# A change to a kernel

A Trainium2 kernel in raw Bass. Each change is traced through the code before it is run; then its result is given, and at the end why.

## The inputs

From the reference program:

~~~python
kernel_name = 'mk_gnn_ffn_d4_gnn_r32_0f6aa9'
~~~

The reference program's inputs, by name, type and shape:

~~~text
x: float32 [3125, 256]
src: int32 [53125]
dst: int32 [53125]
edge_attr_64: float32 [53125, 64]
edge_type_8: int32 [53125]
L0_gnn_g0: float32 [256]
L0_gnn_b0: float32 [256]
L0_gnn_W1a: float32 [256, 256]
L0_gnn_b1a: float32 [256]
L0_gnn_g1: float32 [256]
L0_gnn_bt1: float32 [256]
L0_gnn_W1b: float32 [256, 256]
L0_gnn_b1b: float32 [256]
L0_gnn_W2a: float32 [256, 256]
L0_gnn_b2a: float32 [256]
L0_gnn_g2: float32 [256]
L0_gnn_bt2: float32 [256]
L0_gnn_W2b: float32 [256, 256]
L0_gnn_b2b: float32 [256]
L0_ffn_W_fx: float32 [256, 512]
L0_ffn_b_fx: float32 [512]
L0_ffn_W_x: float32 [256, 512]
L0_ffn_b_x: float32 [512]
L0_ffn_W_slice: float32 [64, 64]
L0_ffn_b_slice: float32 [64]
L0_ffn_W_q: float32 [64, 64]
L0_ffn_W_k: float32 [64, 64]
L0_ffn_W_v: float32 [64, 64]
L0_ffn_W_out: float32 [512, 256]
L0_ffn_b_out: float32 [256]
L0_ffn_temperature: float32 [1, 8, 1, 1]
L1_gnn_W: float32 [256, 256]
L1_gnn_att_src: float32 [4, 64]
L1_gnn_att_dst: float32 [4, 64]
L1_gnn_bias: float32 [256]
L1_gnn_lin_w: float32 [256, 256]
L1_gnn_lin_b: float32 [256]
L1_ffn_Wr: float32 [256, 8]
L1_ffn_br: float32 [8]
L1_ffn_ln_g: float32 [8, 256]
L1_ffn_ln_b: float32 [8, 256]
L1_ffn_W1: float32 [8, 256, 1024]
L1_ffn_b1: float32 [8, 1024]
L1_ffn_W2: float32 [8, 1024, 256]
L1_ffn_b2: float32 [8, 256]
L2_gnn_W1: float32 [256, 576]
L2_gnn_b1: float32 [256]
L2_gnn_W2: float32 [256, 256]
L2_gnn_b2: float32 [256]
L2_gnn_W_ih: float32 [768, 256]
L2_gnn_b_ih: float32 [768]
L2_gnn_W_hh: float32 [768, 256]
L2_gnn_b_hh: float32 [768]
L2_ffn_router_w: float32 [32, 256]
L2_ffn_router_b: float32 [32]
L2_ffn_W1: float32 [32, 256, 64]
L2_ffn_b1: float32 [32, 64]
L2_ffn_W2: float32 [32, 64, 256]
L2_ffn_b2: float32 [32, 256]
L3_gnn_basis: float32 [4, 256, 256]
L3_gnn_w_comp: float32 [8, 4]
L3_gnn_bias: float32 [256]
L3_ffn_router_w1: float32 [256, 128]
L3_ffn_router_b1: float32 [128]
L3_ffn_router_w2: float32 [128, 6]
L3_ffn_router_b2: float32 [6]
L3_ffn_expert_w1: float32 [6, 256, 256]
L3_ffn_expert_b1: float32 [6, 256]
L3_ffn_expert_w2: float32 [6, 256, 256]
L3_ffn_expert_b2: float32 [6, 256]
L3_ffn_expert_w3: float32 [6, 256, 256]
L3_ffn_expert_b3: float32 [6, 256]
~~~

## The kernel

This version passes the check below. Parts that the changes do not touch are left out, as marked.

~~~python
from contextlib import ExitStack
import numpy as np
import concourse.bass as bass
from concourse import mybir
ALU = mybir.AluOpType
ACT = mybir.ActivationFunctionType
F32 = mybir.dt.float32
BF16 = mybir.dt.bfloat16
F16 = mybir.dt.float16
I32 = mybir.dt.int32
U32 = mybir.dt.uint32
AX = mybir.AxisListType.X
P = 128
D = 256
KD = D // P
N = 3125
NT = -(-N // P)
NP = NT * P
# ... lines 19 to 23 left out
WT = -(-((E + NT * (P - 1)) // P) // Q) * Q
WP = WT + 1
U = 5
# ... lines 27 to 32 left out
QUADS = WT // Q
BLANK = 64
ROWS = 8192
# ... lines 36 to 45 left out
        self.eng, self.sem, self.base, self.k = eng, sem, 0, 0
    def at(self, base):
        self.base, self.k = base, 0
    def step(self, ins):
        ins.then_inc(self.sem, 1)
        self.k += 1
        self.eng.wait_ge(self.sem, self.base + self.k)
class Stage:
# ... lines 54 to 59 left out
    def sem(self, name):
        self.handles.append(self.nc.alloc_semaphore(f"{name}_{Stage.number}"))
        return self.handles[-1]
    def sems(self, name, n):
        return [self.sem(f"{name}{i}") for i in range(n)]
# ... lines 65 to 95 left out
def written_out(ring, *steps, total=QUADS):
    for q in range(-max(ahead for ahead, _ in steps), total):
        for ahead, step in steps:
            if 0 <= q + ahead < total:
                step(q + ahead, (q + ahead) % ring, (q + ahead) // ring)
def pipeline(eng, ring, *steps, total=QUADS):
    rounds = total // ring - 1
    def turn_of(q):
        for ahead, step in steps:
# ... lines 105 to 119 left out
def setup_memory(nc, ctx):
# ... lines 121 to 123 left out
    def sb(name, shape, dt=F32):
        return ctx.enter_context(nc.sbuf_tensor(name, shape, dt))
    m.X = sb("residual", [P, NT, D])
    m.XN = sb("normed", [P, NT, D])
    m.XT = sb("normed_T", [P, KD, NP])
# ... lines 129 to 131 left out
    m.WS = sb("work", [P, 7168])
    m.PS = ctx.enter_context(nc.psum_tensor("ps", [P, 8, 512], F32))
    m.ident = sb("ident", [P, P])
    m.identb = sb("identb", [P, P], BF16)
    m.iota = sb("iota", [P, P])
    m.upto = sb("upto", [P, P])
    m.before = sb("before", [P, P])
# ... lines 139 to 144 left out
    m.wiota = sb("wiota", [NT, WP])
    m.coef = sb("coef", [P, KD, 2])
    m.gate = sb("gate", [P, NT, 8])
    m.lo1 = sb("lo1", [P, WP])
    m.src1 = sb("src1", [P, WP], I32)
    m.rel1 = sb("rel1", [P, WP], I32)
    m.tn1 = sb("tn1", [1, WP], I32)
    m.tn2 = sb("tn2", [1, WP], I32)
    m.lo_e, m.oth_e = sb("lo_e", [P, ET]), sb("oth_e", [P, ET])
    edges = m.XN[:].rearrange("p t d -> p (t d)")
    m.slot, m.type_e, m.col_e, m.row_e, m.lo_d, m.oth_d = (edges[:, k * ET:(k + 1) * ET] for k in range(6))
    m.record = sb("record", [P, ET], I32)
# ... lines 157 to 162 stand in the diff
    m.iotah = sb("iotah", [P, WP], F16)
    m.zerow = sb("zerow", [P, WP + 1], BF16)
    m.AF = view(m.BIG, 0, NT * AW)
    m.keys = [edges[:, k * ET:(k + 1) * ET].bitcast(I32) for k in range(6, 9)]
# ... lines 167 to 171 left out
    m.rec2 = nc.dram_tensor("rec2", (P * WP, EA + 4), F32).ap()
    m.rows_in = nc.dram_tensor("rows_in", (ROWS + 2 * P, D), F32).ap()
    m.rows_out = nc.dram_tensor("rows_out", (ROWS, D), F32).ap()
    m.table = nc.dram_tensor("table", (NP, D), F32).ap()
    m.table_gat = nc.dram_tensor("table_gat", (NP, D + 10), F32).ap()
# ... lines 177 to 182 stand in the diff
    with Stage(nc) as st:
        pool_step = st.sem("pool_step")
        block = st.block()
        @block.sync
        def _(sp):
            for k in range(3):
                sp.dma_start(m.keys[k], columns[k]).then_inc(m.keys_loaded, 16)
        @block.scalar
        def _(act):
            act.dma_start(m.X[:], x.rearrange("(t p) d -> p t d", p=P)).then_inc(m.x_loaded, 16)
        @block.gpsimd
        def _(pool):
# ... lines 195 to 197 left out
            c.step(g.iota(m.iota[:], [[1, P]], base=0, channel_multiplier=0,
                          allow_small_or_imprecise_dtypes=True))
            c.step(g.iota(m.wiota[:], [[1, WP]], base=0, channel_multiplier=0,
                          allow_small_or_imprecise_dtypes=True))
# ... lines 202 to 204 left out
            c.step(g.iota(m.iotah[:], [[1, WP]], base=0, channel_multiplier=0,
                          allow_small_or_imprecise_dtypes=True))
            c.step(g.affine_select(out=m.real[:], in_=m.ones[:, 0:NT], compare_op=ALU.is_ge, fill=0.0,
                                   base=N - 1, pattern=[[-P, NT]], channel_multiplier=-1))
# ... lines 209 to 225 left out
def sort_slots(nc, m, by_source):
# ... lines 227 to 251 left out
    with Stage(nc) as st:
# ... lines 253 to 256 left out
        block = st.block()
# ... lines 258 to 272 left out
        def _(pool):
            nc.gpsimd.memset(pick[0:2 * LOW].rearrange("p b t -> p (b t)"), 0.0).then_inc(initial, 1)
            nc.gpsimd.memset(parts[0:2 * LOW], 0.0).then_inc(initial, 1)
            nc.gpsimd.memset(ones[0:NT, :], 1.0).then_inc(initial, 1)
            nc.gpsimd.iota(slot, [[0, ET]], base=WT * P, channel_multiplier=1,
                           allow_small_or_imprecise_dtypes=True).then_inc(initial, 1)
        @block.scalar
        def _(act):
            act.wait_ge(initial, 4)
            nc.scalar.mul(pick[0:NT], m.ident[0:NT, 0:NT].unsqueeze(2).to_broadcast([NT, NT, P]), 256.0)
            low = slice(LOW, LOW + NT)
            nc.scalar.copy(pick[low], m.ident[low, low].unsqueeze(2).to_broadcast([NT, NT, P])).then_inc(picked, 1)
# ... lines 285 to 351 left out
def place_edges(nc, m, attr):
    HALF = NP // 2
    R = SG
    with Stage(nc) as st:
        hot, stepped, edged, used, placed, dstep, dstep2 = (
            st.sem(s) for s in ("hot", "stepped", "edged", "used", "placed", "dstep", "dstep2"))
        filled, paired, scattered, returned = (st.sem(s) for s in ("filled", "paired", "scattered", "returned"))
# ... lines 359 to 377 left out
        back = view(m.BB, o + 2 * WT, WP, 2)
# ... lines 379 to 382 left out
        block = st.block()
        @block.scalar
        def _(act):
            act.wait_ge(edged, 1)
            for t in range(STRAIGHT, ET):
                if t >= STRAIGHT + R:
                    act.wait_ge(used, t - STRAIGHT - R + 1)
                nc.scalar.activation(wide[:, t % R, 0:WP], m.iotah[:, 0:WP], ACT.Sign, bias=edge[:, t:t + 1]
                                     ).then_inc(stepped, 1)
# ... lines 392 to 464 left out
def load_group(sp, attr, records, g, u, arrived, size=SG):
    sp.dma_start(records[:, u * size:(u + 1) * size, 0:EA],
                 attr.rearrange("(t p) c -> p t c", p=P)[:, bass.ds(g * size, size), :]).then_inc(arrived[u], 16)
def send_groups(nc, pool, m, records, groups, arrived, sent, filled, size=SG, after=None):
# ... lines 469 to 488 left out
    W = EA + 4
# ... lines 490 to 510 left out
def layernorm(nc, m, src, dst, dstT, picks=0, shared=True, ready=None):
    GROUPS = NT // U
# ... lines 513 to 516 left out
        (dstep, half, whole, vared, rooted, shifted, normed_v, normed_a, turned, evicted) = (st.sem(s) for s in names)
        came = st.sems("came", NT if picks else 0)
        stats, mv = view(m.WS, 0, NT, 6), view(m.WS, NT * 6, NT, 2)
        rstd, shift = (view(m.WS, NT * 8 + k * 32, 32)[:, 0:NT] for k in range(2))
        got = [dst, view(m.BB, 0, NT, D)]
        order = [g * U + s for g in range(GROUPS) for s in (*range(BY_ACT, U), *range(BY_ACT))]
        block = st.block()
        @block.gpsimd
        def _(pool):
            for t in range(NT):
                for k in range(picks):
                    nc.gpsimd.indirect_dma_start(got[k][:, t, :], None, m.results,
                                                 bass.IndirectOffsetOnAxis(ap=m.back[:, k, t:t + 1], axis=0)
                                                 ).then_inc(came[t], 16)
# ... lines 531 to 619 left out
        staged, turned, ps_used = (st.sem(s) for s in ("staged", "turned", "ps_used"))
        ring = view(m.WS, 0, U, D)
        block = st.block()
        if beside is not None:
            @block.sync
            def _(sp):
                beside(sp)
        @block.scalar
        def _(act):
            for i in range(NT // U):
                for s in range(U):
                    t = i * U + s
                    act.wait_ge(turned, t + 1)
                    nc.scalar.copy(ring[:, s, :], tile_at(src, t)).then_inc(staged, 1)
# ... lines 634 to 661 left out
        R = 8
# ... lines 663 to 667 left out
        block = st.block()
        @block.gpsimd
        def _(pool):
            for w in range(WT):
                if w >= RT:
                    pool.wait_ge(summed, w - RT + 1)
                nc.gpsimd.indirect_dma_start(rows[:, w % RT, :], None, table,
                                             bass.IndirectOffsetOnAxis(ap=index[:, w:w + 1], axis=0)
                                             ).then_inc(gathered[w % RT], 16)
# ... lines 677 to 714 left out
def linear_nodes(nc, m, srcT, weight, bias, width, finish, stores=None):
    BANKS = 8
    with Stage(nc) as st:
        loaded, made, biased, taken, stored = (st.sem(s) for s in ("loaded", "made", "biased", "taken", "stored"))
        w = view(m.WS, U * D, KD, width)
        b = m.WS[:, U * D + KD * width:U * D + (KD + 1) * width]
        total = view(m.WS, U * D + (KD + 1) * width, U, width)
        block = st.block()
        @block.sync
        def _(sp):
            sp.dma_start(w, weight.rearrange("(k p) n -> p k n", p=P)).then_inc(loaded, 16)
            if bias is not None:
                sp.dma_start(b, bias.unsqueeze(0).to_broadcast([P, width])).then_inc(loaded, 16)
            if stores is not None:
                sp.dma_start(m.table.rearrange("(t p) d -> p t d", p=P), stores[:]).then_inc(stored, 16)
                sp.wait_ge(stored, 16)
        @block.gpsimd
        def _(pool):
            if stores is not None:
                nc.gpsimd.memset(m.AGG[:], 0.0)
# ... lines 735 to 765 left out
        block = st.block()
        @block.sync
        def _(sp):
            sp.dma_start(gb[:, 0, :], gamma).then_inc(loaded, 16)
            sp.dma_start(gb[:, 1, :], beta).then_inc(loaded, 16)
# ... lines 771 to 788 left out
        def _(act):
            act.wait_ge(vared, 1)
            nc.scalar.activation(std, std, ACT.Sqrt).then_inc(rooted, 1)
def normalise_nodes(nc, m, zT, dst, table):
    with Stage(nc) as st:
        scaled, turned, taken, stored = (st.sem(s) for s in ("scaled", "turned", "taken", "stored"))
        ring = view(m.WS, 0, U, KD, P)
        rows = table.rearrange("(t p) d -> p t d", p=P)
        block = st.block()
        @block.sync
        def _(sp):
            for t in range(0, NT, U):
                sp.wait_ge(taken, t + U)
                sp.dma_start(rows[:, t:t + U, :], dst[:, t:t + U, :]).then_inc(stored, 16)
            sp.wait_ge(stored, 16 * (NT // U))
        @block.gpsimd
        def _(pool):
            for t in range(NT):
                pool.wait_ge(taken, t + 1)
                nc.gpsimd.tensor_copy(m.AGG[:, t, 0:D], dst[:, t, :])
# ... lines 809 to 827 left out
        def _(dve):
            for t in range(NT):
                dve.wait_ge(turned, t + 1)
                nc.vector.tensor_copy(dst[:, t, :], m.PS[:, t % U, 0:D]).then_inc(taken, 1)
# ... lines 832 to 844 left out
        block = st.block()
        @block.sync
        def _(sp):
            sp.dma_start(w, weight.rearrange("(k p) n -> p k n", p=P)).then_inc(loaded, 16)
            sp.dma_start(b, bias).then_inc(loaded, 16)
            sp.dma_start(gb[:, 0, :], gamma).then_inc(loaded, 16)
            sp.dma_start(gb[:, 1, :], beta).then_inc(loaded, 16)
# ... lines 852 to 894 left out
        loaded, scaled, made, biased, taken, stored = (st.sem(s) for s in ("loaded", "scaled", "made", "biased", "taken",
                                                                           "stored"))
# ... lines 897 to 899 left out
        total = view(m.WS, U * D + (KD + 1) * D, U, D)
        block = st.block()
# ... lines 902 to 912 left out
        def _(pool):
            if table is not None:
                for t in range(NT):
                    pool.wait_ge(taken, t + 1)
                    nc.gpsimd.tensor_copy(m.AGG[:, t, 0:D], m.XN[:, t, :])
# ... lines 918 to 954 left out
    layernorm(nc, m, m.X, m.XN, m.XT, ready=m.x_loaded)
# ... lines 956 to 963 left out
def slice_attention(nc, m, a):
    H, C, QG = 8, 64, 64
# ... lines 966 to 992 left out
        block = st.block()
        LOADS = 8 + 5
        @block.gpsimd
        def _(pool):
            for w in (w_sl, w_q, w_k, w_v):
                nc.gpsimd.memset(w, 0.0).then_inc(zeroed, 1)
# ... lines 999 to 1036 left out
        filled = st.sem("filled")
# ... lines 1038 to 1050 left out
        block = st.block()
# ... lines 1052 to 1064 left out
        def _(pool):
            for s in range(U):
                ins = nc.gpsimd.memset(fx[:, s, :, FW - 1], 1.0)
            ins.then_inc(oned, 1)
            send_groups(nc, pool, m, records, range(PLACED, BESIDE), arrived, sent, filled)
# ... lines 1070 to 1171 left out
        block = st.block()
        @block.gpsimd
        def _(pool):
            nc.gpsimd.memset(tok, 0.0).then_inc(zeroed, 1)
            nc.gpsimd.memset(att, 0.0).then_inc(zeroed, 1)
# ... lines 1177 to 1218 left out
        def _(act):
            act.wait_ge(copied, 4)
            for h in halves:
                nc.scalar.activation(att[h, :, h], att[h, :, h], ACT.Exp, scale=SCALE).then_inc(expd, 1)
# ... lines 1223 to 1254 left out
        staged, turned, copied, made, biased, taken = (st.sem(s) for s in names)
        filled = st.sem("filled")
# ... lines 1257 to 1260 left out
        total = view(m.WS, 2 * U * HW, U, D)
        block = st.block()
        @block.sync
        def _(sp):
            for n in range(EARLY - BESIDE):
                if n >= 2:
                    sp.wait_ge(sent[n % 2], n // 2 * 16 * SG)
                load_group(sp, a["edge_attr_64"], records, BESIDE + n, n % 2, arrived)
            for u in range(2):
                sp.wait_ge(sent[u], len(range(u, EARLY - BESIDE, 2)) * 16 * SG)
        @block.gpsimd
        def _(pool):
            send_groups(nc, pool, m, records, range(BESIDE, EARLY), arrived, sent, filled)
        @block.scalar
        def _(act):
            for i in range(NT // U):
                for s in range(U):
                    t = i * U + s
                    act.wait_ge(turned, t + 1)
                    nc.scalar.copy(ring[:, s, :], weights[:, bass.ds(t, 1), :].rearrange("p o d -> p (o d)")
                                   ).then_inc(staged, 1)
# ... lines 1282 to 1322 left out
def graph_attention(nc, m, a):
    H, C = 4, 64
# ... lines 1325 to 1334 left out
        stored = st.sems("stored", U)
# ... lines 1336 to 1343 left out
        block = st.block()
# ... lines 1345 to 1357 left out
        def _(act):
            for t in range(NT):
                act.wait_ge(made, t + 1)
                if t >= U:
                    act.wait_ge(stored[t % U], t // U * 16)
                nc.scalar.copy(row[:, t % U, 0:D], m.PS[:, t % BANKS, 0:D]).then_inc(copied, 1)
# ... lines 1364 to 1407 left out
    with Stage(nc) as st:
        names = ("packed", "turned", "spaced", "apart", "made", "topped", "bested", "initial", "dstep", "pstep")
        packed, turned, spaced, apart, made, topped, bested, initial, dstep, pstep = (st.sem(s) for s in names)
        R, RS, RR, RP = 8, 4, 6, 3
        KP = Q * 3 * H
        MASK = float(2.0 ** 100)
        gathered, stored = st.sems("gathered", RR * Q), st.sems("stored", RR)
# ... lines 1415 to 1430 left out
        block = st.block()
# ... lines 1432 to 1434 left out
            def store(j, u, r):
                g, n = j % RR, j // RR
                for s in range(Q):
                    sp.wait_ge(gathered[g * Q + s], n * 16 + 16)
                sp.dma_start(to[:, j * Q:(j + 1) * Q, :], rows[:, g * Q:(g + 1) * Q, :]).then_inc(stored[g], 16)
# ... lines 1440 to 1550 left out
    with Stage(nc) as st:
# ... lines 1552 to 1555 left out
        R, RT = 8, 4
        came = st.sems("came", R)
# ... lines 1558 to 1563 left out
        block = st.block()
        @block.sync
        def _(sp):
            sp.dma_start(m.AGG[:, :, 0:RW], m.table_gat.rearrange("(t p) c -> p t c", p=P)[:, :, 0:RW]
                         ).then_inc(selfed, 16)
            held = m.edge_rows.rearrange("(p w) c -> p w c", p=P)
# ... lines 1570 to 1682 left out
        block = st.block()
        @block.sync
        def _(sp):
            sp.dma_start(bias, a["L1_gnn_bias"].unsqueeze(0).to_broadcast([P, D])).then_inc(loaded, 16)
# ... lines 1687 to 1696 left out
    def finish(t, ps):
        at = tile_at(m.X, t)
# ... lines 1699 to 1703 left out
def route(nc, m, ne, picks, size, tiles, keep=False):
    C = picks * NT
# ... lines 1706 to 1708 left out
    with Stage(nc) as st:
        filled, dstep, hot, summed, passed = (st.sem(s) for s in ("filled", "dstep", "hot", "summed", "passed"))
# ... lines 1711 to 1716 left out
        which, away, slot, trash = (take(C, picks, NT) for _ in range(4))
        pad = take(NT)
        total, before, first, count = (take(ne) for _ in range(4))
# ... lines 1720 to 1727 left out
        block = st.block()
        if keep:
            @block.sync
            def _(sp):
                sp.dma_start(m.table.rearrange("(t p) d -> p t d", p=P), m.XN[:]).then_inc(m.kept, 16)
        @block.gpsimd
        def _(pool):
            nc.gpsimd.memset(ones, 1.0).then_inc(filled, 1)
            nc.gpsimd.iota(trash, [[P, picks], [0, NT]], base=tiles * size, channel_multiplier=1,
                           allow_small_or_imprecise_dtypes=True).then_inc(filled, 1)
        @block.tensor
        def _(pe):
            pe.wait_ge(hot, 1)
            for k, (a, b) in enumerate(chunks):
                nc.tensor.matmul(m.PS[:, 2 * k, 0:(b - a) * C], m.onesb[:], oh[:, a * C:b * C], start=True, stop=True)
                nc.tensor.matmul(m.PS[:, 2 * k + 1, 0:(b - a) * C], m.notafterb[:], oh[:, a * C:b * C], start=True,
                                 stop=True).then_inc(summed, 1)
        @block.vector
        def _(dve):
# ... lines 1747 to 1751 left out
            v.tensor_tensor(every, flat.unsqueeze(1).to_broadcast([P, ne, C]),
                            m.iota[:, 0:ne].unsqueeze(2).to_broadcast([P, ne, C]), ALU.is_equal).then_inc(hot, 1)
            dve.wait_ge(filled, 2)
# ... lines 1755 to 1771 left out
            c.step(v.tensor_tensor(first, first, count, ALU.subtract))
            c.step(v.scalar_tensor_tensor(before, first, float(size), before, ALU.mult, ALU.subtract))
# ... lines 1774 to 1777 left out
            c.step(v.tensor_copy(m.back[:, 0:picks, :], slot))
            c.step(v.tensor_tensor(slot, slot, away, ALU.add))
            c.step(v.tensor_copy(m.forth[:, 0:picks, :], slot))
            c.step(v.tensor_tensor(shown[0:1], m.iota[0:1, 0:64].unsqueeze(1).to_broadcast([1, ne, 64]),
# ... lines 1782 to 1788 stand in the diff
        names = ("numbered", "dstep", "high", "low", "scaled", "listed", "passed")
        numbered, dstep, high, low, scaled, listed, passed = (st.sem(s) for s in names)
        spare = m.XT[:].rearrange("p k n -> p (k n)")
        at_low = view(spare, 0, C * P // 2).bitcast(BF16).rearrange("p (c n) -> p c n", n=P)
        at_high = view(spare, C * P // 2, C * columns).bitcast(BF16).rearrange("p (k c w) -> p k c w", k=2, c=C)
        by_tile = at_high[:, 0].rearrange("p (k t) w -> p k t w", k=picks)
# ... lines 1795 to 1804 stand in the diff
        def _(dve):
            v, c = nc.vector, Chain(dve, dstep)
            v.tensor_scalar(lo_i, slots, 127, None, ALU.bitwise_and)
            c.step(v.tensor_scalar(hi_i, slots, 7, None, ALU.arith_shift_right))
            v.tensor_copy(hi, hi_i)
            c.step(v.tensor_copy(lo, lo_i))
            v.tensor_tensor(at_high[:, 0], m.iota[:, 0:columns].unsqueeze(1).to_broadcast([P, C, columns]),
                            bcast(hi, [P, C, columns]), ALU.is_equal).then_inc(high, 1)
            for n in range(CHUNKS):
                mine = slice(n * C // CHUNKS, (n + 1) * C // CHUNKS)
# ... lines 1815 to 1821 stand in the diff
            act.wait_ge(high, 1)
# ... lines 1823 to 1829 stand in the diff
            pe.wait_ge(scaled, 1)
            for i in range(C):
                if i % (C // CHUNKS) == 0:
                    pe.wait_ge(low, i // (C // CHUNKS) + 1)
                mm = nc.tensor.matmul(m.PS[:, 0, 0:2 * columns], at_low[:, i, :], at_high[:, :, i, :], start=(i == 0),
                                      stop=(i == C - 1))
            mm.then_inc(listed, 1)
def send_rows(nc, m, picks, beside=None):
    with Stage(nc) as st:
        sent, loaded = st.sem("sent"), st.sem("loaded")
        block = st.block()
        if beside is not None:
            @block.sync
            def _(sp):
                sp.wait_ge(loaded, 16 * beside(sp, loaded))
        @block.gpsimd
        def _(pool):
            for k in range(picks):
                for t in range(NT):
                    nc.gpsimd.indirect_dma_start(m.rows_in, bass.IndirectOffsetOnAxis(ap=m.forth[:, k, t:t + 1], axis=0),
                                                 m.XN[:, t, :], None).then_inc(sent, 16)
            pool.wait_ge(sent, 16 * picks * NT)
def send_and_mix(nc, m, a, beside):
# ... lines 1853 to 1858 left out
    with Stage(nc) as st:
        sent, came, loaded, masked, mixed, made, taken = (
            st.sem(s) for s in ("sent", "came", "loaded", "masked", "mixed", "made", "taken"))
        block = st.block()
        @block.sync
        def _(sp):
            for i in range(IL):
                sp.dma_start(comp[i * NB:(i + 1) * NB, :], a["L3_gnn_w_comp"]).then_inc(loaded, 16)
            sp.dma_start(basis, a["L3_gnn_basis"].rearrange("b i d -> (b i) d").rearrange("(q p) d -> p q d", p=IL * NB)
                         ).then_inc(loaded, 16)
            sp.wait_ge(came, 16 * beside(sp, came))
        @block.gpsimd
        def _(pool):
# ... lines 1872 to 1875 left out
            g.affine_select(out=mv, in_=mv, compare_op=ALU.is_ge, fill=0.0, base=0, pattern=[[-NB, IL], [0, NR]],
                            channel_multiplier=1).then_inc(masked, 1)
            pool.wait_ge(masked, 2)
            g.affine_select(out=mv, in_=mv, compare_op=ALU.is_ge, fill=0.0, base=NB - 1,
                            pattern=[[NB, IL], [0, NR]], channel_multiplier=-1).then_inc(masked, 1)
            for t in range(NT):
                g.indirect_dma_start(m.rows_in, bass.IndirectOffsetOnAxis(ap=m.forth[:, 0, t:t + 1], axis=0),
                                     m.XN[:, t, :], None).then_inc(sent, 16)
# ... lines 1884 to 1895 left out
        def _(pe):
            pe.wait_ge(mixed, 1)
            for q in range(NR * KD):
# ... lines 1899 to 1923 stand in the diff
                v.scalar_tensor_tensor(at, got[1][:, t, :], m.gate[:, t, 5:6], at, ALU.mult, ALU.add
# ... lines 1925 to 1934 stand in the diff
    W = (2 * N + NE * (P - 1)) // P
    HALF = SG // 2
    assert W % RING == 0 and 2 * EARLY + W == ET // HALF
    layernorm(nc, m, m.X, m.XN, m.XT)
# ... lines 1939 to 1944 left out
    route(nc, m, NE, 2, P, W, keep=True)
    list_rows(nc, m, 2, W)
    with Stage(nc) as st:
        names = ("turned", "shaped", "made", "active", "done", "ready", "smalls")
        turned, shaped, made, active, done, ready, smalls = (st.sem(s) for s in names)
        R = RING
        filled = st.sem("filled")
        arrived, sent = st.sems("arrived", R), st.sems("sent", R)
        came, came1, stored = (st.sems(s, R) for s in ("came", "came1", "stored"))
# ... lines 1954 to 1963 left out
        xs, ys = ([view(m.WS, o + (k * R + q) * D, D) for q in range(R)] for k in range(2))
        xT = [view(m.WS, o + (2 * R + q) * D, KD, P) for q in range(2)]
        block = st.block()
        w1d = a["L1_ffn_W1"].rearrange("e (k p) h -> e p k h", p=P)
        m.results = m.rows_out[0:W * P]
        rout = m.results.rearrange("(w p) d -> w p d", p=P)
        @block.sync
        def _(sp):
            sp.dma_start(ln_g, a["L1_ffn_ln_g"].rearrange("p (e k) -> p e k", k=KD)).then_inc(smalls, 16)
            sp.dma_start(ln_b, a["L1_ffn_ln_b"].rearrange("p (e k) -> p e k", k=KD)).then_inc(smalls, 16)
            sp.dma_start(b1, a["L1_ffn_b1"].rearrange("p (e k) -> p e k", k=KH)).then_inc(smalls, 16)
            sp.dma_start(b2, a["L1_ffn_b2"].rearrange("e d -> (e d)").unsqueeze(0).to_broadcast([P, NE * D])
                         ).then_inc(smalls, 16)
            def load_w1(d, u, r):
                e = expert_of(nc, sp, m, d, NE)
                sp.wait_ge(made, KH * d + KH)
                sp.dma_start(w1[u], w1d[bass.ds(e, 1)].rearrange("o p k h -> (o p) k h")).then_inc(came1[u], 16)
            def store(d, u, r):
                sp.wait_ge(ready, d + 3)
                sp.dma_start(rout[bass.ds(d, 1)].rearrange("o p d -> (o p) d"), ys[u]).then_inc(stored[u], 16)
# ... lines 1984 to 1993 left out
        def _(pool):
            pool.wait_ge(m.kept, 16)
            def gather(d):
                if d >= R:
                    pool.wait_ge(turned, d + 1)
                nc.gpsimd.indirect_dma_start(xs[d % R], None, m.table,
                                             bass.IndirectOffsetOnAxis(ap=m.list[:, d:d + 1], axis=0)
                                             ).then_inc(came[d % R], 16)
# ... lines 2002 to 2055 left out
        def _(dve):
            v = nc.vector
            def shape(d, u, r):
# ... lines 2059 to 2066 left out
            def finish(d, u, r):
# ... lines 2068 to 2083 left out
        loaded, made, shown, turned, dstep, differed, expd, passed, vared, rooted, shifted = (st.sem(s) for s in names)
# ... lines 2085 to 2088 left out
        W = 8
# ... lines 2090 to 2095 left out
        total = view(m.WS, 1500 + 7 * NT * W + 64, 32)[:, 0:NT]
        block = st.block()
        @block.sync
        def _(sp):
            sp.dma_start(w, weight.rearrange("(k p) n -> p k n", p=P)).then_inc(loaded, 16)
            sp.dma_start(b, bias.unsqueeze(1)).then_inc(loaded, 16)
            if beside is not None:
                beside(sp)
# ... lines 2104 to 2119 left out
        def _(pe):
            make_logits(nc, pe, m, srcT, KX, w, flat, ne, W, loaded, made, shown, turned)
        @block.gpsimd
        def _(pool):
            if again:
                pool.wait_ge(shifted, 1)
                for t in range(BY_ACT, NT):
                    nc.gpsimd.tensor_scalar(m.XN[:, t, :], m.XN[:, t, :], rstd[:, t:t + 1], shift[:, t:t + 1],
                                            ALU.mult, ALU.add)
# ... lines 2129 to 2180 left out
    GROUPS = NT // U
# ... lines 2182 to 2191 left out
        came = st.sems("came", NT)
# ... lines 2193 to 2201 left out
        got = [m.XN, view(m.BB, 0, NT, D)]
        block = st.block()
# ... lines 2204 to 2220 left out
        def _(pool):
            for t in range(NT):
                for k in range(2):
                    nc.gpsimd.indirect_dma_start(got[k][:, t, :], None, m.results,
                                                 bass.IndirectOffsetOnAxis(ap=m.back[:, k, t:t + 1], axis=0)
                                                 ).then_inc(came[t], 16)
            nc.gpsimd.memset(m.AGG[:], 0.0)
# ... lines 2228 to 2343 left out
def edge_update(nc, m, a):
# ... lines 2345 to 2349 left out
    with Stage(nc) as st:
        names = ("loaded", "oned", "indexed", "hot", "turned", "tcopied", "made", "mixed", "active", "summed",
                 "added")
        loaded, oned, indexed, hot, turned, tcopied, made, mixed, active, summed, added = (
            st.sem(s) for s in names)
        R, RS = 8, 4
        gathered, came = st.sems("gathered", RS * Q), st.sems("came", R)
        rows = view(m.WS, 0, RS * Q, CW)
        blanked = st.sem("blanked")
# ... lines 2359 to 2369 left out
        block = st.block()
# ... lines 2371 to 2499 left out
        block = st.block()
# ... lines 2501 to 2567 left out
def one_expert(nc, m, a):
    NE, HD = 32, 64
    W = (N + NE * (P - 1)) // P
# ... lines 2571 to 2573 left out
        loaded, made, shown, turned, dstep, passed = (st.sem(s) for s in names)
# ... lines 2575 to 2582 left out
        block = st.block()
        @block.sync
        def _(sp):
            sp.dma_start(wr, a["L2_ffn_router_w"].rearrange("(k p) n -> p k n", p=P)).then_inc(loaded, 16)
            sp.dma_start(br, a["L2_ffn_router_b"].unsqueeze(1)).then_inc(loaded, 16)
        @block.scalar
        def _(act):
            show_logits(nc, act, m, flat, br, NE, loaded, made, shown)
        @block.tensor
        def _(pe):
            make_logits(nc, pe, m, m.XT, KD, wr, flat, NE, NE, loaded, made, shown, turned)
# ... lines 2594 to 2624 left out
    with Stage(nc) as st:
        names = ("turned", "shaped", "copied", "made", "active", "done", "ready", "oned", "biased")
        turned, shaped, copied, made, active, done, ready, oned, biased = (st.sem(s) for s in names)
        R = 8
        WARM = 48
        came, stored = st.sems("came", R), st.sems("stored", R)
# ... lines 2631 to 2637 left out
        ys = [view(m.WS, o + q * D, D) for q in range(4)]
# ... lines 2639 to 2641 left out
        m.results = m.rows_out[0:W * P]
        rout = m.results.rearrange("(w p) d -> w p d", p=P)
        block = st.block()
        @block.sync
        def _(sp):
# ... lines 2647 to 2649 left out
            def store(d, u, r):
                sp.wait_ge(ready, d + 3)
                sp.dma_start(rout[bass.ds(d, 1)].rearrange("o p d -> (o p) d"), ys[u % 4]).then_inc(stored[u], 16)
# ... lines 2653 to 2708 left out
        def _(dve):
            v = nc.vector
            def shape(d, u, r):
# ... lines 2712 to 2714 left out
            def finish(d, u, r):
# ... lines 2716 to 2725 left out
def relations(nc, m, a):
    NR = 8
    layernorm(nc, m, m.X, m.XN, m.XT, picks=1, shared=False)
    w = view(m.AF, 0, KD * NR * D).rearrange("p (k r d) -> p k r d", k=KD, r=NR)
    with Stage(nc) as st:
        staged, made, taken_a, taken_v = (st.sem(s) for s in ("staged", "made", "taken_a", "taken_v"))
        stored = st.sems("stored", U)
# ... lines 2733 to 2735 left out
        block = st.block()
# ... lines 2737 to 2765 left out
        def _(act):
# ... lines 2767 to 2769 left out
            for i in range(NT // U):
                for s in range(U):
                    t = i * U + s
                    act.wait_ge(made, 2 * t + 2)
                    nc.scalar.copy(ring[:, s, :, :], m.XT[:, :, bass.ds(t * P, P)]).then_inc(staged, 1)
# ... lines 2775 to 2789 left out
        block = st.block()
        @block.vector
        def _(dve):
            nc.vector.memset(m.AGG[:], 0.0)
# ... lines 2794 to 2797 left out
        block = st.block()
        @block.sync
        def _(sp):
            sp.dma_start(bias, a["L3_gnn_bias"].unsqueeze(0).to_broadcast([P, D])).then_inc(loaded, 16)
        @block.vector
        def _(dve):
            c = Chain(dve, dstep)
            dve.wait_ge(loaded, 16)
            c.step(nc.vector.tensor_tensor(m.XN[:], m.AGG[:, :, 0:D], bias.unsqueeze(1).to_broadcast([P, NT, D]),
                                           ALU.add))
            c.step(nc.vector.scalar_tensor_tensor(m.X[:], m.XN[:], 0.0, m.X[:], ALU.max, ALU.add))
def deep_experts(nc, m, a, out):
    NE, HR = 6, 128
    layernorm(nc, m, m.X, m.XN, m.XT)
    routed = view(m.BB, 0, 1, NP)
    with Stage(nc) as st:
# ... lines 2814 to 2816 left out
        block = st.block()
        @block.sync
        def _(sp):
            sp.dma_start(w, a["L3_ffn_router_w1"].rearrange("(k p) n -> p k n", p=P)).then_inc(loaded, 16)
            sp.dma_start(b, a["L3_ffn_router_b1"]).then_inc(loaded, 16)
        @block.tensor
        def _(pe):
            pe.wait_ge(loaded, 32)
            for i in range(NP // CH // 2):
                for u in range(2):
                    n = i * 2 + u
                    pe.wait_ge(taken, n + 1)
                    for k in range(KD):
                        mm = nc.tensor.matmul(m.PS[:, u, 0:CH], w[:, k, :], m.XT[:, k, bass.ds(n * CH, CH)],
# ... lines 2831 to 2833 left out
        def _(act):
            act.sem_inc(taken, 2)
            act.wait_ge(loaded, 32)
            for i in range(NP // CH // 2):
                for u in range(2):
                    n = i * 2 + u
                    act.wait_ge(made, n + 1)
                    nc.scalar.activation(routed[:, 0, bass.ds(n * CH, CH)], m.PS[:, u, 0:CH], ACT.Relu, bias=b
# ... lines 2842 to 2848 stand in the diff
        S2 = 2 * P
        W = (2 * N + NE * (S2 - 1)) // S2
        R, RX = 6, 3
        camex, came1, came2, came3, stored = (st.sems(s, R) for s in ("camex", "came1", "came2", "came3", "stored"))
        w = [[view(m.BB, (2 * k + q) * KD * D, KD, D) for q in range(2)] for k in range(3)]
        o = 6 * KD * D
        h1, h2 = ([view(m.BB, o + (2 * k + q) * KD * S2, KD, S2) for q in range(2)] for k in range(2))
        b1, b2 = view(m.AF, 0, NE, KD), view(m.AF, 16, NE, KD)
        b3 = m.AF[:, 32:32 + NE * D]
# ... lines 2858 to 2865 stand in the diff
        def _(sp):
            sp.dma_start(b1, a["L3_ffn_expert_b1"].rearrange("p (e k) -> p e k", k=KD)).then_inc(smalls, 16)
            sp.dma_start(b2, a["L3_ffn_expert_b2"].rearrange("p (e k) -> p e k", k=KD)).then_inc(smalls, 16)
            sp.dma_start(b3, a["L3_ffn_expert_b3"].rearrange("e d -> (e d)").unsqueeze(0).to_broadcast([P, NE * D])
                         ).then_inc(smalls, 16)
            def load_w(layer, used, came):
                def step(d, u, r):
                    e = expert_of(nc, sp, m, d, NE)
                    sp.wait_ge(used, d + 1)
# ... lines 2875 to 2890 stand in the diff
                for s in range(2):
                    c = 2 * d + s
# ... lines 2893 to 2898 stand in the diff
            def turn_in(d, u, r):
                pe.wait_ge(camex[u], 32 * r + 32)
                pe.wait_ge(shaped, d + 1)
                for k in range(KD):
                    for s in range(2):
                        mm = te.transpose(m.PS[:, u % 2, k * S2 + s * P:k * S2 + (s + 1) * P],
                                          xs[u % RX][:, s, k * P:(k + 1) * P], m.ident[:])
                mm.then_inc(turned, 1)
            def layer(n, src, ready_in, came, free, made):
                def step(d, u, r):
                    pe.wait_ge(ready_in, d + 3)
                    pe.wait_ge(came[u], 16 * r + 16)
# ... lines 2911 to 2918 left out
            def last(d, u, r):
                pe.wait_ge(active2, d + 3)
                pe.wait_ge(came3[u], 16 * r + 16)
                pe.wait_ge(ready, d + 1)
# ... lines 2923 to 2926 left out
                mm.then_inc(done, 1)
            pe.sem_inc(turned, RX)
            for sem in (made1, made2, done):
# ... lines 2930 to 2933 left out
        def _(act):
# ... lines 2935 to 2945 left out
            for sem in (active1, active2):
                act.sem_inc(sem, 2)
            act.wait_ge(smalls, 48)
            pipeline(act, R, (1, relu(0, h1, b1, made1, made2, active1)), (0, relu(1, h2, b2, made2, done, active2)),
                     total=W)
        @block.vector
        def _(dve):
            v = nc.vector
            def shape(d, u, r):
                dve.wait_ge(turned, d + RX + 1)
                dve.wait_ge(made1, d + 1)
                v.tensor_copy(xT[u % 2].rearrange("p k n -> p (k n)"), m.PS[:, u % 2, :]).then_inc(shaped, 1)
# ... lines 2958 to 2974 stand in the diff
    pe.wait_ge(loaded, 32)
    done = 0
    for n in range(chunks + 1):
# ... lines 2978 to 3038 left out
    ins = {k[3:]: nc.dram_tensor(k, a.shape, mybir.dt.from_np(a.dtype), kind="ExternalInput").ap()
           for k, a in arrays.items()}
# ... lines 3041 to 3044 left out
~~~

## The check

Each version is built for the chip and then run in the instruction-level simulator with its race detector on. The run must end, and the outputs must be finite and agree with the reference within bounds. A version can fail by a data race, a semaphore race, a deadlock, NaN or inf, wrong values, a read of memory that it has not written, or a refusal by the build. The simulator fills memory that was never written with NaN and refuses most reads of bytes that still belong to an earlier tile.

## Change 1, to the kernel above

~~~diff
--- before.py
+++ after.py
@@ -157,6 +157,7 @@
     m.forth, m.back = sb("forth", [P, 2, NT], I32), sb("back", [P, 2, NT], I32)
     m.expert = sb("expert", [1, 64], I32)
     m.list = sb("list", [P, 64], I32)
+    m.home = sb("home", [P, 64], I32)
     m.onesb = sb("onesb", [P, P], BF16)
     m.notafterb = sb("notafterb", [P, P], BF16)
     m.beforeb = sb("beforeb", [P, P], BF16)
@@ -177,6 +178,7 @@
     m.edge_rows = nc.dram_tensor("edge_rows", (P * WT, D + 10), F32).ap()
     m.second_ih = nc.dram_tensor("second_ih", (P, KD + 1, 3 * D), F32).ap()
     m.placed = nc.dram_tensor("placed", (P * WP, 2), F32).ap()
+    m.by_pick = nc.dram_tensor("by_pick", (2 * NP + P * 64, D), F32).ap()
     m.table_rel = nc.dram_tensor("table_rel", (8 * NP, D), F32).ap()
     return m
 def constants(nc, m, x, columns):
@@ -1782,7 +1784,7 @@
                                    first[0:1].unsqueeze(2).to_broadcast([1, ne, 64]), ALU.is_ge))
             c.step(v.reduce_sum(expertf[0:1], shown[0:1].rearrange("p e w -> p w e"), AX))
             c.step(v.tensor_scalar(m.expert[:], expertf[0:1], 1.0, None, ALU.subtract))
-def list_rows(nc, m, picks, columns):
+def list_rows(nc, m, picks, columns, homes=False):
     C = picks * NT
     CHUNKS = 5
     with Stage(nc) as st:
@@ -1795,10 +1797,13 @@
         lo_i, hi_i = (view(m.WS, k * 64, C).bitcast(I32) for k in range(2))
         lo, hi = (view(m.WS, 128 + k * 64, C) for k in range(2))
         number, part = m.WS[:, 256:257], m.WS[:, 320:320 + columns]
+        home, other, empty, away = (m.WS[:, 384 + k * 64:384 + k * 64 + columns] for k in range(4))
         slots = m.forth[:, 0:picks, :].rearrange("p k t -> p (k t)")
         block = st.block()
         @block.gpsimd
         def _(pool):
+            nc.gpsimd.iota(away, [[P, columns]], base=2 * NP + P, channel_multiplier=1,
+                           allow_small_or_imprecise_dtypes=True)
             nc.gpsimd.iota(number, [[0, 1]], base=0, channel_multiplier=1, allow_small_or_imprecise_dtypes=True
                            ).then_inc(numbered, 1)
         @block.vector
@@ -1815,7 +1820,16 @@
                 one_hot_rows(v, m, at_low[:, mine, :], lo[:, mine]).then_inc(low, 1)
             dve.wait_ge(listed, 1)
             c.step(v.tensor_copy(part, m.PS[:, 0, columns:2 * columns]))
-            v.scalar_tensor_tensor(m.list[:, 0:columns], m.PS[:, 0, 0:columns], float(P), part, ALU.mult, ALU.add)
+            if not homes:
+                v.scalar_tensor_tensor(m.list[:, 0:columns], m.PS[:, 0, 0:columns], float(P), part, ALU.mult, ALU.add)
+                return
+            c.step(v.scalar_tensor_tensor(home, m.PS[:, 0, 0:columns], float(P), part, ALU.mult, ALU.add))
+            dve.wait_ge(numbered, 1)
+            c.step(v.scalar_tensor_tensor(empty, home, float(P), away, ALU.is_lt, ALU.mult))
+            v.scalar_tensor_tensor(m.home[:, 0:columns], home, float(P), empty, ALU.subtract, ALU.add)
+            c.step(v.tensor_scalar(other, home, float(P + NP), float(NP), ALU.is_ge, ALU.mult))
+            c.step(v.scalar_tensor_tensor(other, home, float(P), other, ALU.subtract, ALU.subtract))
+            v.tensor_scalar(m.list[:, 0:columns], other, 0.0, None, ALU.max)
         @block.scalar
         def _(act):
             act.wait_ge(numbered, 1)
@@ -1823,7 +1837,11 @@
             nc.scalar.mul(at_high[:, 1], at_high[:, 0], number).then_inc(passed, 1)
             act.wait_ge(passed, 1)
             for t in range(NT):
-                ins = nc.scalar.mul(by_tile[:, :, t, :], by_tile[:, :, t, :], float(t))
+                if homes:
+                    for k in range(picks):
+                        ins = nc.scalar.mul(by_tile[:, k, t, :], by_tile[:, k, t, :], float(k * NT + t + 1))
+                else:
+                    ins = nc.scalar.mul(by_tile[:, :, t, :], by_tile[:, :, t, :], float(t))
             ins.then_inc(scaled, 1)
         @block.tensor
         def _(pe):
@@ -1899,25 +1917,27 @@
                 if q >= 4:
                     pe.wait_ge(taken, q - 3)
                 nc.tensor.matmul(m.PS[:, q % 4, 0:D], mixer, basis[:, q, :], start=True, stop=True).then_inc(made, 1)
-def fetch_rows(nc, m, picks, out):
-    with Stage(nc) as st:
-        came, half, whole, stored = st.sems("came", NT), st.sem("half"), st.sem("whole"), st.sem("stored")
-        XTf = m.XT[:].rearrange("p k n -> p (k n)")
-        got = [m.XN, XTf.rearrange("p (t d) -> p t d", d=D)]
+def add_picks(nc, m, out):
+    GROUPS = NT // U
+    with Stage(nc) as st:
+        came = [st.sems(f"came{k}_", GROUPS) for k in range(2)]
+        half, whole, stored = st.sem("half"), st.sem("whole"), st.sem("stored")
+        got = [m.XN[:], m.XT[:].rearrange("p k n -> p (k n)").rearrange("p (t d) -> p t d", d=D)]
+        held = [m.by_pick[k * NP:(k + 1) * NP].rearrange("(t p) d -> p t d", p=P) for k in range(2)]
         rows = out.rearrange("(t p) d -> p t d", p=P)
         block = st.block()
-        @block.gpsimd
-        def _(pool):
-            for t in range(NT):
-                for k in range(picks):
-                    nc.gpsimd.indirect_dma_start(got[k][:, t, :], None, m.results,
-                                                 bass.IndirectOffsetOnAxis(ap=m.back[:, k, t:t + 1], axis=0)
-                                                 ).then_inc(came[t], 16)
+        @block.scalar
+        def _(act):
+            for g in range(GROUPS):
+                at = slice(g * U, g * U + U)
+                act.dma_start(got[1][:, at, :], held[1][:, at, :]).then_inc(came[1][g], 16)
         @block.vector
         def _(dve):
             v = nc.vector
             for t in range(NT):
-                dve.wait_ge(came[t], 16 * picks)
+                if t % U == 0:
+                    dve.wait_ge(came[0][t // U], 16)
+                    dve.wait_ge(came[1][t // U], 16)
                 at = m.X[:, t, :]
                 v.scalar_tensor_tensor(at, got[0][:, t, :], m.gate[:, t, 4:5], at, ALU.mult, ALU.add).then_inc(half, 1)
                 dve.wait_ge(half, t + 1)
@@ -1925,10 +1945,13 @@
                                        ).then_inc(whole, 1)
         @block.sync
         def _(sp):
+            for g in range(GROUPS):
+                at = slice(g * U, g * U + U)
+                sp.dma_start(got[0][:, at, :], held[0][:, at, :]).then_inc(came[0][g], 16)
             for t in range(0, NT, U):
                 sp.wait_ge(whole, t + U)
                 sp.dma_start(rows[:, t:t + U, :], m.X[:, t:t + U, :]).then_inc(stored, 16)
-            sp.wait_ge(stored, 16 * (NT // U))
+            sp.wait_ge(stored, 16 * GROUPS)
 def expert_pair(nc, m, a):
     NE, HD = 8, 1024
     KH = HD // P
@@ -2842,7 +2865,7 @@
                                          ).then_inc(taken, 1)
     gates(nc, m, a["L3_ffn_router_w2"], a["L3_ffn_router_b2"], NE, True, hidden=routed, routed=True)
     route(nc, m, NE, 2, 2 * P, (2 * N + NE * (2 * P - 1)) // (2 * P), keep=True)
-    list_rows(nc, m, 2, (2 * N + NE * (2 * P - 1)) // (2 * P) * 2)
+    list_rows(nc, m, 2, (2 * N + NE * (2 * P - 1)) // (2 * P) * 2, homes=True)
     with Stage(nc) as st:
         names = ("turned", "shaped", "made1", "active1", "made2", "active2", "done", "ready", "smalls")
         turned, shaped, made1, active1, made2, active2, done, ready, smalls = (st.sem(s) for s in names)
@@ -2858,8 +2881,6 @@
         xs = [view(m.WS, q * 2 * D, 2, D) for q in range(RX)]
         o = RX * 2 * D
         xT, ys = ([view(m.WS, o + (2 * k + q) * 2 * D, 2, D) for q in range(2)] for k in range(2))
-        m.results = m.rows_out[0:W * S2]
-        rout = m.results.rearrange("(w s p) d -> w p s d", s=2, p=P)
         wd = [a[f"L3_ffn_expert_w{q + 1}"].rearrange("e (k p) n -> e p k n", p=P) for q in range(3)]
         block = st.block()
         @block.sync
@@ -2875,16 +2896,18 @@
                     sp.dma_start(w[layer][u % 2], wd[layer][bass.ds(e, 1)].rearrange("o p k n -> (o p) k n")
                                  ).then_inc(came[u], 16)
                 return step
-            def store(d, u, r):
-                sp.wait_ge(ready, d + 3)
-                sp.dma_start(rout[bass.ds(d, 1)].rearrange("o p s d -> (o p) s d"), ys[u % 2]).then_inc(stored[u], 16)
             pipeline(sp, R, (4, load_w(0, made1, came1)), (3, load_w(1, made2, came2)),
-                     (2, load_w(2, done, came3)), (0, store), total=W)
-            for u in range(R):
-                sp.wait_ge(stored[u], 16 * (W // R + (1 if u > 3 else 0)))
+                     (2, load_w(2, done, came3)), total=W)
         @block.gpsimd
         def _(pool):
             pool.wait_ge(m.kept, 32)
+            BACK = 4
+            def scatter(d):
+                pool.wait_ge(ready, d + 3)
+                for s in range(2):
+                    c = 2 * d + s
+                    nc.gpsimd.indirect_dma_start(m.by_pick, bass.IndirectOffsetOnAxis(ap=m.home[:, c:c + 1], axis=0),
+                                                 ys[d % 2][:, s, :], None).then_inc(stored[d % R], 16)
             for d in range(W):
                 if d >= RX:
                     pool.wait_ge(turned, d + 1)
@@ -2893,6 +2916,12 @@
                     nc.gpsimd.indirect_dma_start(xs[d % RX][:, s, :], None, m.table,
                                                  bass.IndirectOffsetOnAxis(ap=m.list[:, c:c + 1], axis=0)
                                                  ).then_inc(camex[d % R], 16)
+                if d >= BACK:
+                    scatter(d - BACK)
+            for d in range(W - BACK, W):
+                scatter(d)
+            for u in range(R):
+                pool.wait_ge(stored[u], 32 * (W // R + (1 if u < W % R else 0)))
         @block.tensor
         def _(pe):
             te = nc.tensor
@@ -2958,17 +2987,16 @@
             def finish(d, u, r):
                 e = expert_of(nc, dve, m, d, NE)
                 dve.wait_ge(done, d + 3)
-                dve.wait_ge(stored[(u + 4) % R], 16 * r + 16)
+                if d >= 2:
+                    dve.wait_ge(stored[(d - 2) % R], (d - 2) // R * 32 + 32)
                 v.tensor_tensor(ys[u % 2], m.PS[:, 6 + u % 2, :].rearrange("p (s d) -> p s d", s=2),
                                 b3[:, bass.ds(e * D, D)].unsqueeze(1).to_broadcast([P, 2, D]), ALU.add
                                 ).then_inc(ready, 1)
             dve.sem_inc(shaped, 2)
             dve.sem_inc(ready, 2)
-            for u in range(4, R):
-                dve.sem_inc(stored[u], 16)
             dve.wait_ge(smalls, 48)
-            pipeline(dve, R, (3, shape), (0, finish), total=W)
-    fetch_rows(nc, m, 2, out)
+            written_out(R, (3, shape), (0, finish), total=W)
+    add_picks(nc, m, out)
 def make_logits(nc, pe, m, srcT, kx, w, flat, ne, width, loaded, made, shown, turned):
     logits = m.PS[:, 4:6, :].rearrange("p b e -> p (b e)")
     chunks = NP // CH
~~~

### Trace

1. The hunks, in order.
   - `setup_memory` adds `m.home` ([P, 64] I32, 256 bytes a partition) and the DRAM tensor `by_pick` (2·3200 + 8192 = 14592 rows of 256).
   - `list_rows` takes `homes`, four views of `m.WS` at 384, 448, 512 and 576, an iota into `away`, a new DVE tail, and another ACT scale (k·25+t+1).
   - `fetch_rows` becomes `add_picks`: plain loads of `by_pick` from SP and ACT, with semaphores `came[k][g]`.
   - `deep_experts` drops the SP `store`, scatters `ys` from Pool by `m.home`, counts `stored` in 32s, and unrolls DVE with `written_out`.

2. Constants. N=3125, NT=25, NP=3200, with NE=6 and S2=256. W = (6250 + 6·255)//256 = 7780//256 = 30, so `columns`=60 and C=50. W%R = 0 for R=6. Node tile 24 holds 3125 − 3072 = 53 real nodes; partitions 53 to 127 are padding.

3. Encoding in `list_rows`. The scale is at most 50 and `number` at most 127, so both are exact in bf16. An occupied slot gives home = (k·25+t+1)·128 + p; an empty one gives 0.
   - Occupied: `empty` is 0, and `m.home` = k·3200 + t·128 + p.
   - Empty: −128 + 6400 + 128 + p + 128c = 6400 + 128c + p, at most 6400 + 59·128 + 127 = 14079, below 14592 and unique.
   - List: `other` is 3200 for k=1, leaving t·128+p; an empty slot gives −128, clamped to 0, as before.
   The arithmetic holds.

4. Order in that tail. Could `away` be read early? Its iota has no increment, but the next Pool iota increments `numbered`. The Trainium skill says each Q7 core begins instruction N+1 after its share of N, and that completion joins all eight cores, so the second completion covers the first. `dve.wait_ge(numbered, 1)` reads it. `home`, `empty` and both writes of `other` go through `c.step` before their readers. The PSUM operand is a single tensor input, read by VectorE. The views end at 640 of 7168 words and do not meet `part` at 320 to 379. With `homes=False` the extra iota writes only 576 and up, unread there.

5. ACT scale. `at_high[:, 1]` is finished by `passed` before `at_high[:, 0]` is rescaled, and the last of the fifty instructions carries `scaled`. ACT is strict FIFO, so PE's wait covers all.

6. Ring of `ys`. `ready` starts at 2, so `pool.wait_ge(ready, d + 3)` means finish(d) is done. Finish(2) waits `stored[0]`≥32, both halves of scatter 0. Finish(8) waits `stored[0]`≥64, scatter 6. Finish(29) waits `stored[3]` ≥ 27//6·32+32 = 160, scatter 27. Scatter d+6 cannot fill the count of scatter d early: it needs finish(d+6), which follows finish(d+2), which waited for scatter d. The tail waits 32·5 = 160 on each, and each receives five pairs. The removed seeds of `stored` are matched by `if d >= 2`.

7. Could Pool and DVE block each other? Pool issues gather(d), then scatter(d−4). Scatter(d−4) needs finish(d−4), which on DVE follows shape(d−1), which needs gather(d−1), already issued. Finish(d) needs scatter(d−2), issued after gather(d+2) and before gather(d+3); gather(d+2) waits turned≥d+3, turn(d−1). PE's look-ahead for `turn_in` is left out; on the printed lines no cycle appears.

8. `add_picks` itself. SP and ACT each load five groups of five tiles. DVE waits 16 on `came[0][g]` and `came[1][g]` at t=0, 5, ..., 20, each a separate semaphore with one DMA. `half` orders the two adds on one row, and `whole` orders the stores. Pool's final waits on `stored` precede the next stage, so scatters have landed. The remaining question is whether every loaded row of `by_pick` was written.

9. Who writes rows 0 to 6399? Only the scatters, at rows named by slots that `list_rows` found occupied. Group 4 loads `held[k][:, 20:25, :]`, all 128 partitions, so rows 3125 to 3199 and 6325 to 6399 are read. These belong to the padding nodes. They would be written only if a padding node had a slot among the 60 columns.

10. The slots come from `m.forth`. `route` copies `slot` to `m.back`, then does `v.tensor_tensor(slot, slot, away, ALU.add)` and copies that to `m.forth`. `trash` is an iota with base tiles·size = 7680 plus 128k plus p, and `pad` and `away` stand beside it. The lines that fill `away` are left out, but the printed ones agree: `rows_in` has `ROWS + 2 * P` rows, and every tile budget counts N, not NP. A padding node therefore carries forth = 7680+128k+p, whose high part is 60 or 61. `at_high` compares with `m.iota[:, 0:columns]`, 0 to 59, so no column matches and the node is not listed.

11. The old path escaped this: `fetch_rows` gathered by `m.back`, taken before `away` was added, out of `m.results`, whose 7680 rows were all stored. The new path has no such address for padding, and no printed line clears `by_pick`. So 75 rows per pick are read without a writer.

12. Consequence at t=24. XN and XT on partitions 53 to 127 receive the NaN fill. `scalar_tensor_tensor` computes NaN·gate + X = NaN whatever the gate, even 0. SP stores `m.X[:, 20:25, :]` to `rows`, which spans all NP rows of `out`. Real rows are untouched, as every operation is per partition; a later crop of the output is in lines left out.

13. Weighing. Slot arithmetic, semaphore counts and the ring close. The certain fault on every schedule is the load of unwritten padding rows, which brings NaN into DVE's first add of tile 24 and into `out`. The forecast is NaN, with a refused unwritten read as the near alternative, and a pass only if padding is cropped and never inspected.

Verdict before the run: it produces NaN or inf (chance of passing: 20 in 100).

### Result

The version produced NaN or inf.

~~~text
NonfiniteError: by_pick has 19200 nan elements, 11.71875%
~~~

## Trying a fix

Steps 9 and 11 found it. The 19200 NaN elements are 75 padding rows of 256. Since 19200 is 11.71875% of 163840 = 128·5·256, the message counts one group-4 load of `by_pick`, not the whole tensor. The repair loads only real rows and zeroes the rest of tile 24 on chip.

~~~diff
--- before.py
+++ after.py
@@ -1922,14 +1922,23 @@
     with Stage(nc) as st:
         came = [st.sems(f"came{k}_", GROUPS) for k in range(2)]
-        half, whole, stored = st.sem("half"), st.sem("whole"), st.sem("stored")
+        half, whole, stored, cleared = (st.sem(s) for s in ("half", "whole", "stored", "cleared"))
+        FULL, REST = N // P, N % P
         got = [m.XN[:], m.XT[:].rearrange("p k n -> p (k n)").rearrange("p (t d) -> p t d", d=D)]
         held = [m.by_pick[k * NP:(k + 1) * NP].rearrange("(t p) d -> p t d", p=P) for k in range(2)]
         rows = out.rearrange("(t p) d -> p t d", p=P)
         block = st.block()
+        def load(eng, k):
+            for g in range(GROUPS):
+                at = slice(g * U, min(g * U + U, FULL))
+                eng.dma_start(got[k][:, at, :], held[k][:, at, :]).then_inc(came[k][g], 16)
+            eng.wait_ge(cleared, 2)
+            eng.dma_start(got[k][0:REST, FULL, :], held[k][0:REST, FULL, :]).then_inc(came[k][GROUPS - 1], 16)
+        @block.gpsimd
+        def _(pool):
+            for k in range(2):
+                nc.gpsimd.memset(got[k][:, FULL, :], 0.0).then_inc(cleared, 1)
         @block.scalar
         def _(act):
-            for g in range(GROUPS):
-                at = slice(g * U, g * U + U)
-                act.dma_start(got[1][:, at, :], held[1][:, at, :]).then_inc(came[1][g], 16)
+            load(act, 1)
         @block.vector
         def _(dve):
@@ -1937,6 +1946,8 @@
             for t in range(NT):
                 if t % U == 0:
-                    dve.wait_ge(came[0][t // U], 16)
-                    dve.wait_ge(came[1][t // U], 16)
+                    for k in range(2):
+                        dve.wait_ge(came[k][t // U], 32 if t // U == GROUPS - 1 else 16)
+                    if t // U == GROUPS - 1:
+                        dve.wait_ge(cleared, 2)
                 at = m.X[:, t, :]
                 v.scalar_tensor_tensor(at, got[0][:, t, :], m.gate[:, t, 4:5], at, ALU.mult, ALU.add).then_inc(half, 1)
@@ -1946,7 +1957,5 @@
         @block.sync
         def _(sp):
-            for g in range(GROUPS):
-                at = slice(g * U, g * U + U)
-                sp.dma_start(got[0][:, at, :], held[0][:, at, :]).then_inc(came[0][g], 16)
+            load(sp, 0)
             for t in range(0, NT, U):
                 sp.wait_ge(whole, t + U)
~~~

Tile 24 is read only on partitions 0 to 52, whose rows the scatters wrote. Partitions 53 to 127 hold zeros, so finite gates leave X unchanged there. Both memsets precede the partial loads, and DVE waits for 32 on the last group's semaphores. The new risks are that doubled count and a comparison of padding output; a slip in scatter or home order could still show as wrong values. A pass is likely. Chance of passing: 86 in 100.

The patched version passed the check.

The pass confirms that no unwritten row of `by_pick` is read any more and that the doubled count on the last group closes. It does not show what a chip returns, as the patched version was not run on one. The patch is a cure: it stops reading rows that nobody writes. Tile 24's loads are now separate and wait for both memsets. DVE's own wait on `cleared` adds no order, because both `came` waits at 32 already imply it. The scatters and the slot arithmetic stay as the change made them.

## Why change 1 failed

The deciding rule, that a load must not read the NaN with which never-written memory is filled, comes from the check and the message. The load itself is stopped, before any add of that group's tiles; which pick's load it was is not named, and both give the same count.

On a chip, not run, stale DRAM bytes would reach only partitions 53–127 of tile 24, since the adds are per partition; real rows stay right. It is likely only the checker that objects, the crop of the output being left out.

The trace in hindsight. The forecast was right. Steps 9 to 11 decided it; step 10 rested partly on the left-out fill of `away`.

Step 13 is false in "a pass only if padding is cropped and never inspected": the message stops at `by_pick`, so cropping `out` could not have given a pass. Step 4 is false in "The views end at 640": the last ends at 576 + 60 = 636.

Step 12's spread of NaN into the add and `out`, repeated in step 13, was not reached. Step 7 left PE's look-ahead open; the patched version, which keeps those queues, ended in the simulator. The failing run points the same way: exactly 75 unwritten rows in the load means that the group's other 565 rows had been scattered.

To carry over. When a gather by per-node index is replaced by a scatter to home rows plus dense loads, compare the rows the loads cover (NP) with the rows the scatter can name (N), padding nodes included.
